# A change to a kernel

A Trainium2 kernel in raw Bass. Each change is traced through the code before it is run; then its result is given, and at the end why.

## The inputs

From the reference program:

~~~python
kernel_name = 'mk_prb_d2_jaxref_r8_669eb8'
~~~

The reference program's inputs, by name, type and shape:

~~~text
L0_attn_x: float32 [8, 256, 256]
L0_attn_Wqkv_w: float32 [288, 256]
L0_attn_Wqkv_b: float32 [288]
L0_attn_out_w: float32 [256, 256]
L0_attn_out_b: float32 [256]
L0_ffn_wq_gate: int32 [704, 256]
L0_ffn_s_gate: float32 [704]
L0_ffn_wq_up: int32 [704, 256]
L0_ffn_s_up: float32 [704]
L0_ffn_wq_down: int32 [256, 704]
L0_ffn_s_down: float32 [256]
L1_attn_wq_codes: float32 [256, 2048]
L1_attn_wq_scales: float32 [8, 2048]
L1_attn_bq: float32 [2048]
L1_attn_wk_codes: float32 [256, 2048]
L1_attn_wk_scales: float32 [8, 2048]
L1_attn_bk: float32 [2048]
L1_attn_wv_codes: float32 [256, 2048]
L1_attn_wv_scales: float32 [8, 2048]
L1_attn_bv: float32 [2048]
L1_attn_wo_codes: float32 [2048, 256]
L1_attn_wo_scales: float32 [64, 256]
L1_attn_bo: float32 [256]
L1_ffn_gate_w: float32 [16, 256]
L1_ffn_w1: float32 [16, 176, 256]
L1_ffn_w2: float32 [16, 256, 176]
L1_ffn_w3: float32 [16, 176, 256]
L1_ffn_sw1: float32 [352, 256]
L1_ffn_sw2: float32 [256, 352]
L1_ffn_sw3: float32 [352, 256]
~~~

## The kernel

This version passes the check below. Parts that the changes do not touch are left out, as marked.

~~~python
from contextlib import ExitStack
import numpy as np
import concourse.bass as bass
from concourse import mybir
F32 = mybir.dt.float32
R32 = mybir.dt.float32r
I32 = mybir.dt.int32
U32 = mybir.dt.uint32
ALU = mybir.AluOpType
ACT = mybir.ActivationFunctionType
AX = mybir.AxisListType
ds = bass.ds
P = 128
SEQS, SEQ, D = 8, 256, 256
TOKENS = SEQS * SEQ
DC = D // P
PAIR = 2 * SEQ
TURNS = TOKENS // PAIR
TP = PAIR // P
EPS = 1e-5
HEADS0, HD0 = 16, 16
QKV0 = D + 2 * HD0
# ... lines 23 to 25 left out
HEADS1, HD1 = 16, 128
FEAT = HEADS1 * HD1
# ... lines 28 to 30 left out
REP = P // HD0
SMALL = DC + 1 + 2 * len(HT) + 2 * HD0
TILES = TOKENS // P
MASKED = -1.0e30
class Signal:
    def __init__(self, sem, per_turn=0, head=0):
        self.sem, self.per_turn, self.head = sem, per_turn, head
    def at(self, turn, n):
        return turn * self.per_turn + (self.head + n)
def stage_layer0(nc, ctx, dram):
    QW = D + P + HD0
    V_AT = P - HD0
# ... lines 43 to 46 left out
    def sem(name):
        return ctx.enter_context(nc.semaphore(name))
# ... lines 49 to 52 left out
    columns = sb("columns", [P, 3, HEADS1])
# ... lines 54 to 58 left out
    s_both = sb("sT", [P, 2, len(ST), PAIR], R32)
    sT = [s_both[:, i] for i in range(2)]
    q_both = s_both[:, :, 0:DC, :]
    qT = [q_both[:, i] for i in range(2)]
    region_late = nc.sbuf_base
    xn1T = [sb(f"xn1T{i}", [P, DC, PAIR], R32) for i in range(2)]
    gated_s = sb("gated_s", [P, 2, PAIR])
# ... lines 66 to 69 left out
    lgT = sb("lgT", [2 * EXPERTS, PAIR])
# ... lines 71 to 73 left out
    xnT = [sb(f"xnT{i}", [P, DC, PAIR], R32) for i in range(2)]
# ... lines 75 to 77 left out
    gated = sb("gated", [P, 2, PAIR])
# ... lines 79 to 83 left out
    q3 = sb("q3", [P, 2, HEADS0 // DC, SEQ], R32)
    x1 = [sb("x1_even", [P, TP, D]), x1_odd]
    k3 = sb("k3", [P, 2, DC, SEQ], R32)
    codes = sb("codes", [P, AHEAD, PC])
    scales = sb("scales", [P, AHEAD, PC])
    assert nc.sbuf_base <= region_heads + 4 * HEADS0 * PAIR
    nc.sbuf_base = region_heads + 4 * HEADS0 * PAIR
# ... lines 91 to 93 left out
    hT = [sb(f"hT{i}", [P, len(HT), PAIR], R32) for i in range(2)]
# ... lines 95 to 100 left out
    w_v = sb("w_v_l0", [P, DC, 2, HD0], R32)
# ... lines 102 to 104 left out
    bv = small[:, SMALL - 2 * HD0:].rearrange("p (i d) -> p i d", i=2)
# ... lines 106 to 114 left out
    vf = sb("vf", [P, 2, 2, HD0])
    neg_max = sb("neg_max", [P, 2, 4])
    sums = sb("sums", [P, TP, HEADS0])
# ... lines 118 to 139 left out
    ps_s = [psum(f"ps_s{i}") for i in range(2)]
    ps_t = psum("ps_t")
    ps_c = psum("ps_c")
    ps_b = psum("ps_b0")
    DC_HEADS = HEADS0 // DC
    def heads_of(j, nj):
        return [c * DC_HEADS + j + a for a in range(nj) for c in range(DC)]
    turn_units = []
    for s in range(2):
        turn_units += [(s, 0, j, 2) for j in range(0, DC_HEADS, 2)]
        turn_units += [(s, 1, j, 1) for j in range(DC_HEADS)]
    NU = len(turn_units)
    units = [(p, *u) for p in range(TURNS) for u in turn_units]
    ALL = len(units)
# ... lines 154 to 161 left out
    BANKED = len(BACK[0]) - 1
# ... lines 163 to 188 left out
        for n, at in enumerate(BACK_AT[p]):
            back_at.setdefault(b + at, []).append((p, n))
    for g, item in ctx_at.items():
# ... lines 192 to 195 left out
    NI = len(order)
# ... lines 197 to 199 left out
    LAST = NI - 3
# ... lines 201 to 216 left out
    qkv_parts = [(raw_qkv[:, :, 0:D], [w[:, :, 0:D] for w in w_qkv], HD0 ** -0.5),
# ... lines 218 to 221 left out
                  *[(raw_s13[:, c, :], [w[:, c, :] for w in w_s13]) for c in range(DC)]]
    OUT_WEIGHTS, LATE_AT, LATE_LOADS = 1, 5, 6
    own = sem("dve_own")
    x_half, x_got = sem("x_half"), sem("x_got")
    qkv_in, gate_up_in, ob_in, late_in = (sem(n) for n in ("qkv_in", "gate_up_in", "ob_in", "late_in"))
    biased, scaled = sem("biased"), sem("scaled")
    filled, const_ok, pads_zero = (sem(n) for n in ("filled", "const_ok", "pads_zero"))
    qkv_high, qkv_ready, small_ok, consts_r = sem("qkv_high"), sem("qkv_ready"), sem("small_ok"), sem("consts_r")
# ... lines 230 to 235 stand in the diff
    item_full = Signal(sem("item_full"))
    item_act = Signal(sem("item_act"))
    item_done = Signal(sem("item_done"), head=len(ps_m))
    q_out = [sem(f"q_out{s}") for s in range(2)]
    q3_got = [sem(f"q3_got{s}") for s in range(2)]
    s_full = Signal(sem("s_full"))
    max_ok = Signal(sem("max_ok"))
    p_ok = Signal(sem("p_ok"), head=2)
# ... lines 244 to 267 left out
    w_out = [Signal(sem(f"w_out{i}"), 32, 32) for i in range(2)]
    def sync(sp):
# ... lines 270 to 274 left out
        def chunk(n):
            m, half, h = n // CHUNKS, n % CHUNKS // (CHUNKS // 2), n % (CHUNKS // 2) * (PC // HD1)
# ... lines 277 to 280 left out
            for i in range(2):
                sp.dma_start(dram["w_head"][m, h:h + PC // HD1, :, i * D + half * HD1:i * D + (half + 1) * HD1].rearrange("h p n -> p h n"),
                             parts[i][:, n % 2, :].bitcast(F32).rearrange("p (h n) -> p h n", n=HD1)).then_inc(w_out[n % 2].sem, 16)
# ... lines 284 to 287 left out
        def store_q(p, c):
            sp.wait_ge(item_done.sem, item_done.at(0, number["q", p, c] + 1))
            if p:
                sp.wait_ge(q3_got[1], 64 * p)
            for s in range(2):
                sp.dma_start(dram["q_scr"][s, c].rearrange("i p t -> p i t"),
                             q_both[:, :, c, s * SEQ:(s + 1) * SEQ].bitcast(F32)).then_inc(q_out[s], 16)
        def load_q(p, s):
# ... lines 296 to 306 stand in the diff
            for i in range(2):
                sp.dma_start(dram["xn1T"][2 * p + i], xn1T[i][:].bitcast(F32).rearrange("p c n -> p (c n)")).then_inc(xT_out.sem, 16)
        def store_sum(p):
            sp.wait_ge(b_done.sem, b_done.at(0, back_count(p, BACK[p].index(PAIRS[-1]) + 1)))
            sp.dma_start(dram["x1"][p], x1[p % 2][:].rearrange("p t n -> p (t n)")).then_inc(x1_out.sem, 16)
        def store_logits(p):
            sp.wait_ge(b_done.sem, b_done.at(0, back_count(p, BACK[p].index(("logit", 0)) + 1)))
# ... lines 314 to 324 left out
        for i in range(2):
            sp.sem_inc(w_out[i].sem, 32)
# ... lines 327 to 359 left out
        for i in range(2):
            sp.wait_ge(w_out[i].sem, w_out[i].at(TURNS * CHUNKS // 2, 0))
        return store_normed, store_logits, store_sum
    def gpsimd(pool):
# ... lines 364 to 380 left out
        def split(n):
            b, a = n % 2, n % AHEAD
            pool.wait_ge(w_in[a].sem, w_in[a].at(n // AHEAD + 1, 0))
            pool.wait_ge(w_out[b].sem, w_out[b].at(n // 2, 0))
            if n < CHUNKS:
                pool.tensor_scalar(scales[:, a, :], scales[:, a, :], HD1 ** -0.5, None, ALU.mult).then_inc(scaled, 1)
# ... lines 387 to 395 left out
        def lows(items):
            for kind, p, i in items:
# ... lines 398 to 427 left out
    def scalar(act):
        act.sem_inc(p_ok.sem, 2)
        def exps(g):
# ... lines 431 to 433 left out
            for a, h in enumerate(heads_of(j, nj)):
                last = act.activation(probs[:, g % 3, a * w:(a + 1) * w], ps_s[g % 2][:, a * w:(a + 1) * w], ACT.Exp,
                                      bias=neg_max[:, g % 2, a:a + 1], scale=1.0,
                                      accum_out=sums[:, 2 * s + t, h:h + 1])
            last.then_inc(p_ok.sem, 1)
        def high_probs(g):
            act.wait_ge(t_full.sem, t_full.at(0, g + 1))
            act.wait_ge(pv_ok.sem, pv_ok.at(0, g - 1))
            act.activation(pT[0][:, g % 2, :], ps_t[:], ACT.Copy).then_inc(t_high.sem, 1)
        def high_of(item, dst, src, bias=None):
            act.wait_ge(item_full.sem, item_full.at(0, number[item] + 1))
            if bias is None:
                act.activation(dst, src, ACT.Copy).then_inc(item_act.sem, 1)
            else:
                act.activation(dst, src, ACT.Identity, bias=bias).then_inc(item_act.sem, 1)
# ... lines 449 to 475 left out
        def early_item(item):
# ... lines 477 to 479 left out
            if kind == "q":
                high_of(item, qT[0][:, i, :], bank(item)[:], bq[:, i:i + 1])
            if kind == "kv":
                act.wait_ge(item_full.sem, item_full.at(0, number[item] + 1))
                act.activation(k3[0:P // DC, i, 0, :], bank(item)[0:P // DC, 0:SEQ], ACT.Identity, bias=bk[0:P // DC])
                act.activation(k3[P // DC:P, i, 1, :], bank(item)[P // DC:P, 0:SEQ], ACT.Identity, bias=bk[P // DC:P])\
# ... lines 486 to 499 left out
        def step(g):
            if 2 <= g < ALL + 2:
                high_probs(g - 2)
            if g < ALL:
                exps(g)
# ... lines 505 to 512 left out
            if g in sums_at:
                p, i = sums_at[g]
                act.wait_ge(rinv_ok.sem, rinv_ok.at(0, TP * p + i + 1))
                act.activation(rinv_wide[:].rearrange("p (h d) -> p h d", h=HEADS0),
                               rinv[:].unsqueeze(2).to_broadcast([P, HEADS0, HD0]), ACT.Copy).then_inc(wide_ok.sem, 1)
# ... lines 518 to 539 left out
    def vector(dve):
# ... lines 541 to 545 left out
        def count(ins):
            linked[0] += 1
            ins.then_inc(own, 1)
        def settle():
            dve.wait_ge(own, linked[0])
# ... lines 551 to 569 left out
        def low_of(item, dst, src, high, bias=None):
            dve.wait_ge(item_act.sem, item_act.at(0, act_number[item] + 1))
            if bias is None:
                dve.tensor_tensor(dst, src, high.bitcast(F32), ALU.subtract).then_inc(item_done.sem, 1)
            else:
                dve.scalar_tensor_tensor(out=dst, in0=src, scalar=bias, in1=high.bitcast(F32), op0=ALU.add,
# ... lines 576 to 617 left out
        def keys_values(item):
            s, out = item[2], bank(item)
            dve.wait_ge(item_act.sem, item_act.at(0, act_number[item] + 1))
            for c in range(DC):
                low_rows = slice(c * P // DC + 2 * HD0, (c + 1) * P // DC)
                dve.scalar_tensor_tensor(out=k3[low_rows, s, c, :], in0=out[low_rows, 0:SEQ], scalar=bk[low_rows],
                                         in1=k3[low_rows, s, c, :].bitcast(F32), op0=ALU.add, op1=ALU.subtract)
            by_part = out[:, SEQ:SEQ + 4 * HD0].rearrange("p (t i d) -> p i t d", t=2, i=2)
# ... lines 626 to 631 left out
        def early_item(item):
# ... lines 633 to 635 left out
            if kind == "q":
                low_of(item, qT[1][:, i, :], bank(item)[:], qT[0][:, i, :], bq[:, i:i + 1])
# ... lines 638 to 673 left out
        for n, (raw, (high, low), scale) in enumerate(qkv_parts):
            dve.wait_ge(qkv_high, n + 1)
            dve.scalar_tensor_tensor(out=low, in0=raw, scalar=scale, in1=high.bitcast(F32), op0=ALU.mult, op1=ALU.subtract)\
                .then_inc(qkv_ready, 1)
        dve.wait_ge(qkv_in, 32)
        dve.tensor_scalar(bq, bq, HD0 ** -0.5, None, ALU.mult).then_inc(small_ok, 1)
# ... lines 680 to 689 left out
        def step(g):
            if g < ALL:
                nh = DC * units[g][4]
                dve.wait_ge(s_full.sem, s_full.at(0, g + 1))
                dve.tensor_reduce(neg_max[:, g % 2, 0:nh], ps_s[g % 2][:].rearrange("p (h k) -> p h k", h=nh), AX.X,
                                  ALU.max, negate=True).then_inc(max_ok.sem, 1)
            if 2 <= g < ALL + 2:
                dve.wait_ge(t_high.sem, t_high.at(0, g - 1))
                dve.tensor_tensor(pT[1][:, g % 2, :], ps_t[:], pT[0][:, g % 2, :].bitcast(F32), ALU.subtract)\
# ... lines 699 to 702 left out
            if g in sums_at:
                p, i = sums_at[g]
                dve.wait_ge(p_ok.sem, p_ok.at(0, p * NU + group_end[i] + 1))
                dve.reciprocal(rinv[:], sums[:, i, :]).then_inc(rinv_ok.sem, 1)
# ... lines 707 to 711 left out
            if g in ln_at:
                p, half = ln_at[g]
                own_half = slice(half * TP // 2, (half + 1) * TP // 2)
                normalise(half * TP // 2, tiles_of(x_in[:, p % 2])[own_half], tiles_of(xn)[own_half], ln_done)
# ... lines 716 to 735 left out
            if LATE_AT < g <= LATE_AT + len(late_parts):
                n = g - LATE_AT - 1
                raw, (high, low) = late_parts[n]
                dve.wait_ge(late_high, n + 1)
                dve.tensor_tensor(low, raw, high.bitcast(F32), ALU.subtract).then_inc(late_ready, 1)
# ... lines 741 to 743 left out
    def tensor(pe):
        pe.sem_inc(pv_ok.sem, 2)
        def product3(out, lhs, rhs, start, stop):
            for n, (i, j) in enumerate(((0, 0), (0, 1), (1, 0))):
                last = pe.matmul(out, lhs[i], rhs[j], start=start and n == 0, stop=stop and n == 2, skip_group_check=True)
            return last
        def shared(p, n):
# ... lines 751 to 761 left out
            if kind == "ffs":
                at = (i % 2) * SHARED + ST[i // 2]
                for c in range(DC):
                    last = product3(out[:], [w[:, c, at:at + P] for w in w_s13], [x[:, c, :] for x in xn1T],
# ... lines 766 to 770 left out
            else:
                for t in range(2):
                    for m in range(len(ST)):
                        last = product3(out[:, t * D:(t + 1) * D], [x[:, m, (2 * i + t) * P:(2 * i + t + 1) * P] for x in sT],
# ... lines 775 to 782 left out
        def full(last):
            last.then_inc(item_full.sem, 1)
        def scores(g):
            p, s, t, j, nj = units[g]
            nh, w = DC * nj, (t + 1) * P
            out = ps_s[g % 2]
            if g == 0:
                pe.wait_ge(consts_r, 2)
# ... lines 791 to 796 stand in the diff
            for a in range(nj):
                last = pe.matmul(out[:, a * DC * w:(a + 1) * DC * w].rearrange("p (c k) -> p c k", c=DC),
                                 q3[:, s, j + a, t * P:(t + 1) * P], k3[:, s, :, 0:w],
                                 start=False, stop=(a == nj - 1), skip_group_check=True)
            last.then_inc(s_full.sem, 1)
        def transposes(g):
            pe.wait_ge(p_ok.sem, p_ok.at(0, g + 1))
            pe.wait_ge(t_low.sem, t_low.at(0, g))
            for b in range(4):
                last = pe.transpose(ps_t[:, b * P:(b + 1) * P], probs[:, g % 3, b * P:(b + 1) * P], ident[:])
            last.then_inc(t_full.sem, 1)
        def context(g):
# ... lines 809 to 812 left out
            for a in range(nj):
                at = V_AT - (j + a) * HD0
                for k in range(t + 1):
                    high, low = (x[:, g % 2, :].rearrange("q (a c k n) -> q a k c n", a=nj, c=DC, k=t + 1)[:, a, k] for x in pT)
                    vh, vl = (v_wide[:, (i * TP + 2 * s + k) * P + at:][:, 0:P] for i in range(2))
                    first, end = j + a + k == 0, (j + a == DC_HEADS - 1 and k == t)
                    out = ps_c[:, 0:D].rearrange("q (c n) -> q c n", c=DC)
                    pe.matmul(out, vh, high, start=first, stop=False, skip_group_check=True)
                    pe.matmul(out, vh, low, start=False, stop=False, skip_group_check=True)
                    last = pe.matmul(out, vl, high, start=False, stop=end, skip_group_check=True)
            last.then_inc(pv_ok.sem, 1)
        def item_work(item):
# ... lines 825 to 850 left out
            if kind == "q":
                for c in range(DC):
                    last = product3(out[:], [w[:, c, i * P:(i + 1) * P] for w in w_qkv], [x[:, c, :] for x in xnT],
                                    c == 0, c == DC - 1)
            if kind == "kv":
                for c in range(DC):
                    product3(out[:, 0:SEQ], [w[:, c, D:D + P] for w in w_qkv],
                             [x[:, c, i * SEQ:(i + 1) * SEQ] for x in xnT], c == 0, False)
                for t in range(2):
                    for c in range(DC):
                        for a in range(2):
                            last = pe.matmul(out[:, SEQ + t * 2 * HD0:SEQ + (t + 1) * 2 * HD0],
# ... lines 863 to 877 left out
            if kind == "out":
                for c in range(DC):
                    product3(out[:, 0:D], [x[:, i, c, :] for x in cT], [w[:, c, :] for w in w_o], c == 0, False)
# ... lines 881 to 894 left out
        def step(g):
            if g < ALL:
                scores(g)
# ... lines 898 to 911 left out
    return dict(sync=sync, gpsimd=gpsimd, scalar=scalar, vector=vector, tensor=tensor, steps=ALL, flushed=END,
                banks=(ps_m, ps_s, ps_t, ps_c, ps_b), ident=ident, columns=columns, neg_max=neg_max_a, sums=sums_a,
                regions=(region_back, region_main, region_heads, region_top),
                items=(item_done.sem, item_done.at(0, LAST), item_done.at(0, LAST + 1), item_done.at(0, NI)),
                exps=(p_ok.sem, p_ok.at(0, ALL)), halves=(t_low.sem, t_low.at(0, ALL)),
                back=(b_done.sem, b_done.at(0, BANKED * TURNS)),
# ... lines 918 to 926 left out
def stage_second(nc, ctx, dram, layer):
    H = HEADS1
    G = TURNS * H
    FIRST_EXPERT = 16
# ... lines 931 to 935 left out
    DOWN = 2 * D
    V_PIECES = ((0, 2), (2, 6), (6, 10), (10, H))
    O_PIECES = ((0, 4), (4, 8), (8, 12), (12, H))
    def phase(n):
        kind = "XDHU"[n % 4]
        j = (n - {"X": 0, "U": 3, "H": 6, "D": 9}[kind]) // 4
        return (kind, j) if 0 <= j < SLOT_TILES else (None, 0)
# ... lines 943 to 950 stand in the diff
    def sb(name, shape, dt=F32):
        return nc.alloc_sbuf_tensor(name, shape, dt)
    def sem(name):
        return ctx.enter_context(nc.semaphore(name))
    region_back, region_main, region_heads, region_top = layer["regions"]
    ident, columns, neg_max, sums = layer["ident"], layer["columns"], layer["neg_max"], layer["sums"]
    nc.sbuf_base = region_main
    w_qk = [sb(f"w_qk{a}", [P, 2, W_HEAD], R32) for a in range(2)]
    xT = [[sb(f"xTa0_{i}", [P, DC, PAIR], R32) for i in range(2)]]
    w_v = [sb(f"w_v{i}", [P, DC, FEAT], R32) for i in range(2)]
    assert nc.sbuf_base == region_heads
    qT = [sb(f"qTa{i}", [P, PAIR], R32) for i in range(2)]
    kT = [sb(f"kTa{i}", [P, PAIR], R32) for i in range(2)]
    v = [sb(f"v{i}", [P, TP, 2 * HD1], R32) for i in range(2)]
    probs = sb("probs_a", [P, 2, 2, SEQ])
    pT = [sb(f"pTa{i}", [P, 2, 512], R32) for i in range(2)]
    oT = [sb(f"oT{i}", [P, PAIR], R32) for i in range(2)]
    xT.append([sb(f"xTa1_{i}", [P, DC, PAIR], R32) for i in range(2)])
    w_out = [sb(f"w_out{i}", [P, 2, H // 2 * D], R32) for i in range(2)]
# ... lines 970 to 972 left out
    xe = sb("xe", [P, TILES, D])
# ... lines 974 to 977 left out
    slots = [sb(f"slot{k}", [P, TILES], I32) for k in range(TOP_K)]
# ... lines 979 to 1001 left out
    before = sb("before", [P, P], R32)
# ... lines 1003 to 1018 left out
    (bank_q, bank_k, bank_y), ps_s, ps_t0, ps_t1, ps_y0 = layer["banks"]
    ps_t, ps_y = [ps_t0, ps_t1], [ps_y0, bank_y]
    SLOT_BANK = (ps_s[0], ps_s[1], bank_q, bank_q, ps_t[1], ps_t[1], ps_s[0], ps_s[1], ps_s[0], ps_s[1], bank_k, ps_t[1])
# ... lines 1022 to 1025 left out
    o_got = [sem(f"o_got{i}") for i in range(len(O_PIECES))]
# ... lines 1027 to 1029 left out
    q_full, k_full, o_full, v_full, y_done = sem("q_full"), sem("k_full"), sem("o_full"), sem("v_full"), sem("y_done")
    q_high, k_high, v_high, o_high = sem("q_high"), sem("k_high"), sem("v_high"), sem("o_high")
    q_done, k_done, v_done, o_done = sem("q_done"), sem("k_done"), sem("v_done"), sem("o_done")
    s_full, max_ok, exp_ok, rinv_ok, p_ok = sem("sa_full"), sem("maxa_ok"), sem("exp_ok"), sem("rinv_aok"), sem("pa_ok")
    t_full, t_high, t_low = sem("ta_full"), sem("ta_high"), sem("ta_low")
    bo_ok, xo_ok, xe_ok, x2_out = sem("bo_ok"), sem("xo_ok"), sem("xe_ok"), sem("x2_out")
# ... lines 1036 to 1038 left out
    turned, lg_taken, shifted, exp_done, own = sem("turned_r"), sem("lg_taken"), sem("shifted"), sem("exp_done"), sem("own_r")
# ... lines 1040 to 1052 left out
    def _(sp):
        store_normed, store_logits, store_sum = layer["sync"](sp)
        def load_head(g):
            sp.dma_start(w_qk[g % 2][:].bitcast(F32), dram["w_head"][0:2, g % H].rearrange("m p n -> p m n")).then_inc(w_got[g % 2], 16)
# ... lines 1057 to 1059 left out
        def resident(to, m, h0, h1, got):
            for i in range(2):
                for c in range(DC):
                    at = i * D + c * HD1
                    sp.dma_start(to[i][:, c, h0 * HD1:h1 * HD1].bitcast(F32).rearrange("p (h n) -> p h n", n=HD1),
                                 dram["w_head"][m, h0:h1, :, at:at + HD1].rearrange("h p n -> p h n")).then_inc(got, 16)
# ... lines 1066 to 1090 left out
        def store(u):
            sp.dma_start(dram["out"].rearrange("(u t p) n -> u p t n", t=TP, p=P)[u], xe[:, u * TP:(u + 1) * TP, :]).then_inc(x2_out, 16)
        sp.dma_start(columns[:], dram["b_columns"]).then_inc(cols_got, 16)
# ... lines 1094 to 1097 left out
        for g in range(G):
            if g + 2 < G:
                sp.wait_ge(k_full, g + 1)
                load_head(g + 2)
            if g == 0:
                store_normed(TURNS - 1)
                sp.wait_ge(layer["items"][0], layer["items"][3])
                resident(w_out, 3, *O_PIECES[0], o_got[0])
                resident(w_v, 2, *V_PIECES[1], v_got[1])
            if g == 1:
                store_logits(TURNS - 1)
                sp.wait_ge(*layer["logits_out"])
                sp.dma_start(lgT[:].rearrange("p (u n) -> p u n", u=TURNS), dram["logits"].rearrange("u p n -> p u n")).then_inc(lg_got, 16)
                resident(w_out, 3, *O_PIECES[1], o_got[1])
# ... lines 1112 to 1114 left out
            if g == 3:
                resident(w_out, 3, *O_PIECES[2], o_got[2])
            if g == 4:
                resident(w_v, 2, *V_PIECES[3], v_got[3])
            if g == 5:
                resident(w_out, 3, *O_PIECES[3], o_got[3])
            if g == 6:
                sp.wait_ge(*layer["normed_out"])
                sp.wait_ge(*layer["turned_out"])
                sp.dma_start(rows[:].rearrange("p (u t) n -> p u (t n)", u=TURNS), dram["xn1"].rearrange("u p n -> p u n")).then_inc(rows_got, 16)
            if g == 7:
                sp.wait_ge(*layer["sums_out"])
                sp.wait_ge(turned, 1)
                sp.dma_start(bo[:], dram["bo"].rearrange("(a n) -> a n", a=1).partition_broadcast(P)).then_inc(xe_got, 16)
                sp.dma_start(xe[:].rearrange("p (u t) n -> p u (t n)", u=TURNS), dram["x1"].rearrange("u p n -> p u n")).then_inc(xe_got, 16)
            if g % H == H // 2 and g // H + 1 < TURNS:
                if g >= H:
                    sp.wait_ge(v_full, g // H * H)
                load_x(g // H + 1)
            if g == FIRST_EXPERT - 2:
                sp.wait_ge(expert_ok, 1)
                for j in range(2):
                    load_up(j)
                    load_down(j)
                sp.wait_ge(sent, 16 * TILES * TOP_K)
                for j in range(3):
                    load_rows(j)
            if g >= FIRST_EXPERT:
                for i in range(6):
# ... lines 1144 to 1153 stand in the diff
        pool.wait_ge(*layer["back"])
        pool.memset(before_f[:], 1.0).then_inc(made, 1)
        pool.memset(all_f[:], 1.0).then_inc(made, 1)
        pool.iota(falling[:], [[-1, EXPERTS]], base=EXPERTS, channel_multiplier=0, allow_small_or_imprecise_dtypes=True)\
            .then_inc(made, 1)
        pool.iota(tile_no[:], [[1, SLOT_TILES]], base=0, channel_multiplier=0, allow_small_or_imprecise_dtypes=True)\
            .then_inc(made, 1)
        pool.wait_ge(made, 4)
# ... lines 1162 to 1170 left out
        for t in range(TILES):
            pool.tensor_tensor(xe[:, t, :], xe[:, t, :], bo[:], ALU.add).then_inc(bo_ok, 1)
# ... lines 1173 to 1196 left out
        for t in range(TILES):
            if t % TP == 0 and t // TP < TURNS - 1:
                pool.wait_ge(xo_ok, 2 * (t // TP + 1))
# ... lines 1200 to 1203 left out
            for k in range(TOP_K):
# ... lines 1205 to 1207 left out
                pool.tensor_tensor(xe[:, t, :], xe[:, t, :], ex[k][:, t % RING, :], ALU.add).then_inc(xe_ok, 1)
# ... lines 1209 to 1213 left out
    def _(act):
        l0_step = layer["scalar"](act)
        l0_step(layer["steps"])
# ... lines 1217 to 1222 left out
        def after_slot(n):
# ... lines 1224 to 1230 left out
            if kind == "H":
# ... lines 1232 to 1245 left out
        for g in range(G + 1):
            now, back, odd, h = g < G, g >= 1, g % 2, g % H
            E = FIRST_EXPERT <= g < G
            if now:
                act.wait_ge(q_full, g + 1)
                act.activation(qT[0][:], bank_q[:], ACT.Identity, bias=columns[:, 0, h:h + 1]).then_inc(q_high, 1)
                if E:
                    after_slot(slot(g, 0))
                flush(l0_step, g, 0)
                act.wait_ge(k_full, g + 1)
                act.activation(kT[0][:], bank_k[:], ACT.Identity, bias=columns[:, 1, h:h + 1]).then_inc(k_high, 1)
                if E:
                    after_slot(slot(g, 1))
                flush(l0_step, g, 1)
            if back:
                for s in range(2):
                    act.wait_ge(t_full, 2 * (g - 1) + s + 1)
                    act.activation(pT[0][:, s, :], ps_t[s][:], ACT.Copy).then_inc(t_high, 1)
# ... lines 1264 to 1269 stand in the diff
                    after_slot(slot(g, 3))
                flush(l0_step, g, 3)
            if now:
                for s in range(2):
                    act.wait_ge(max_ok, 2 * g + s + 1)
                    for t in range(2):
                        last = act.activation(probs[:, s, t, :], ps_s[s][:, t * SEQ:(t + 1) * SEQ], ACT.Exp,
                                              bias=neg_max[:, s, t:t + 1], scale=1.0, accum_out=sums[:, s, t:t + 1])
                    last.then_inc(exp_ok, 1)
                if E:
                    after_slot(slot(g, 4 if odd else 3))
                flush(l0_step, g, 4 if odd else 3)
# ... lines 1282 to 1289 stand in the diff
            if now and not odd:
                take_v(g)
                if E:
                    after_slot(slot(g, 5))
                flush(l0_step, g, 5)
            if g == FIRST_ROUTE:
                act.wait_ge(made, 5)
                act.activation(before[:], before_f[:], ACT.Copy).then_inc(cast, 1)
# ... lines 1298 to 1301 left out
            if g == FIRST_EXPERT - 1:
                weight_high(0)
    @block.vector
    def _(dve):
        l0_step = layer["vector"](dve)
        dve.wait_ge(cols_got, 16)
        dve.tensor_scalar(columns[:, 0, :], columns[:, 0, :], HD1 ** -0.5, None, ALU.mult).then_inc(cols_ok, 1)
        def low(dst, src, high, bias, signal):
            dve.scalar_tensor_tensor(out=dst, in0=src, scalar=bias, in1=high.bitcast(F32), op0=ALU.add,
                                     op1=ALU.subtract).then_inc(signal, 1)
        def after_slot(n):
# ... lines 1313 to 1329 left out
            if kind == "H":
# ... lines 1331 to 1341 left out
        def link(ins):
            steps[0] += 1
            ins.then_inc(own, 1)
            dve.wait_ge(own, steps[0])
# ... lines 1346 to 1350 left out
        ps_lg = ps_t[1][:].rearrange("p (t i e) -> p t i e", t=TILES, i=2)
# ... lines 1352 to 1375 left out
        def routing(part):
# ... lines 1377 to 1397 left out
            if part == 7:
                dve.wait_ge(summed, 1)
                link(dve.tensor_copy(flat(rank), ps_t[1][:, 0:n_rank]))
                dve.tensor_copy(flat(totals[0]), ps_t[1][:, n_rank:2 * n_rank]).then_inc(rank_taken, 1)
# ... lines 1402 to 1433 left out
        l0_step(layer["steps"])
        for g in range(G + 2):
            now, back, odd, h = g < G, 1 <= g <= G, g % 2, g % H
            E = FIRST_EXPERT <= g < G
            if now:
                dve.wait_ge(q_high, g + 1)
                low(qT[1][:], bank_q[:], qT[0][:], columns[:, 0, h:h + 1], q_done)
                if E:
                    after_slot(slot(g, 0))
                flush(l0_step, g, 0)
                dve.wait_ge(k_high, g + 1)
                low(kT[1][:], bank_k[:], kT[0][:], columns[:, 1, h:h + 1], k_done)
                if E:
                    after_slot(slot(g, 1))
                flush(l0_step, g, 1)
            if back:
                for s in range(2):
                    dve.wait_ge(t_high, 2 * (g - 1) + s + 1)
                    dve.tensor_tensor(pT[1][:, s, :], ps_t[s][:], pT[0][:, s, :].bitcast(F32), ALU.subtract).then_inc(t_low, 1)
# ... lines 1453 to 1468 stand in the diff
            if now:
                for s in range(2):
                    dve.wait_ge(s_full, 2 * g + s + 1)
                    dve.tensor_reduce(neg_max[:, s, :], ps_s[s][:].rearrange("p (t k) -> p t k", t=2), AX.X, ALU.max,
                                      negate=True).then_inc(max_ok, 1)
                if FIRST_ROUTE <= g <= LAST_ROUTE:
                    routing(2 * (g - FIRST_ROUTE))
                for s in range(2):
                    dve.wait_ge(exp_ok, 2 * g + s + 1)
                    dve.reciprocal(ps_s[s][:, 0:2], sums[:, s, :]).then_inc(rinv_ok, 1)
                    dve.wait_ge(rinv_ok, 2 * g + s + 1)
                    dve.tensor_tensor(probs[:, s], probs[:, s], ps_s[s][:, 0:2].unsqueeze(2).to_broadcast([P, 2, SEQ]), ALU.mult)\
                        .then_inc(p_ok, 1)
                if E:
                    after_slot(slot(g, 4 if odd else 3))
                flush(l0_step, g, 4 if odd else 3)
# ... lines 1485 to 1492 stand in the diff
            if now and not odd:
                take_v(g)
                flush(l0_step, g, 5)
            if g == FIRST_ROUTE - 1:
                take_logits()
            if FIRST_ROUTE <= g < LAST_ROUTE:
                routing(2 * (g - FIRST_ROUTE) + 1)
    @block.tensor
    def _(pe):
        def product3(out, lhs, rhs, start, stop):
            for n, (i, j) in enumerate(((0, 0), (0, 1), (1, 0))):
                last = pe.matmul(out, lhs[i], rhs[j], start=start and n == 0, stop=stop and n == 2, skip_group_check=True)
            return last
        def project(out, g, m, signal):
            for c in range(DC):
                w = [w_qk[g % 2][:, m, i * D + c * HD1:i * D + (c + 1) * HD1] for i in range(2)]
                last = product3(out[:], w, [x[:, c, :] for x in xT[g // H % 2]], c == 0, c == DC - 1)
            last.then_inc(signal, 1)
        def project_v(g):
            a, pair = g % 2, g % H // 2 * 2
            if a:
                pe.wait_ge(q_done, g + 1)
            else:
                pe.wait_ge(k_done, g + 1)
            if g < H:
# ... lines 1518 to 1520 left out
            for n in range(2):
                t = 2 * a + n
                for c in range(DC):
                    last = product3((bank_k, bank_q)[a][:, n * 2 * HD1:(n + 1) * 2 * HD1], [x[:, c, t * P:(t + 1) * P] for x in xT[g // H % 2]],
                                    [w[:, c, pair * HD1:(pair + 2) * HD1] for w in w_v], c == 0, c == DC - 1)
            last.then_inc(v_full, 1)
        def released(n):
            kind, j = phase(n)
            if kind == "X":
                pe.wait_ge(ex_low, j + 1)
            if kind == "U":
                pe.wait_ge(h_ok, 2 * (j + 1))
            if kind == "H":
                pe.wait_ge(h_low, 2 * (j + 1))
            if kind == "D":
                pe.wait_ge(y_ok, j + 1)
        loaded = {}
        def expert_phase(n):
# ... lines 1539 to 1545 left out
            if kind == "U":
                pe.wait_ge(ex_low, j + 1)
                pe.wait_ge(up_ok, j + 1)
                for c in range(DC):
                    last = product3(out[:, 0:2 * INTER], [x[:, c * P:(c + 1) * P] for x in xeT],
                                    [w[:, j % 2, c * 2 * INTER:(c + 1) * 2 * INTER] for w in we_up], c == 0, c == DC - 1)
                last.then_inc(u_full, 1)
            if kind == "H":
                pe.wait_ge(h_ok, 2 * (j + 1))
                for c in range(2):
                    last = pe.transpose(out[:, c * P:(c + 1) * P], h_f[:, c * P:(c + 1) * P], ident[:])
                last.then_inc(h_full, 1)
            if kind == "D":
                pe.wait_ge(h_low, 2 * (j + 1))
                pe.wait_ge(down_ok, j + 1)
                product3(out[:, 0:D], [x[:, 0:P] for x in hT], [w[:, j % 2, 0:D] for w in we_down], True, False)
# ... lines 1562 to 1567 stand in the diff
            now, back, odd, h = g < G, 1 <= g <= G, g % 2, g % H
            E = FIRST_EXPERT <= g < G
            if now:
                if h == 0:
                    pe.wait_ge(x_got[g // H % 2], 32 * (g // H // 2 + 1))
                pe.wait_ge(w_got[odd], 16 * (g // 2 + 1))
                if g - 1 - odd >= 0:
                    pe.wait_ge(v_done, g - odd)
                if E and odd:
                    released(slot(g - 1, 3))
                if g == 0:
                    pe.wait_ge(layer["items"][0], layer["items"][1])
                project(bank_q, g, 0, q_full)
                if E:
                    pe.wait_ge(p_ok, 2 * (g - 1) + 1)
                    expert_phase(slot(g, 0))
                flush(l0_step, g, 0)
                if g - 2 + odd >= 0:
                    pe.wait_ge(v_done, g - 1 + odd)
                if E and not odd:
                    released(slot(g - 1, 4))
                project(bank_k, g, 1, k_full)
                if E:
                    pe.wait_ge(p_ok, 2 * (g - 1) + 2)
                    expert_phase(slot(g, 1))
                flush(l0_step, g, 1)
            if back:
                for s in range(2):
                    pe.wait_ge(p_ok, 2 * (g - 1) + s + 1)
                    if g >= 2:
                        pe.wait_ge(t_low, 2 * (g - 2) + s + 1)
                        if s == 0:
                            pe.wait_ge(o_done, g - 1)
                    if g == 1 and s == 0:
                        pe.wait_ge(*layer["halves"])
                    if g == 1 and s == 1:
                        pe.wait_ge(layer["items"][0], layer["items"][2])
                    if s == 1:
# ... lines 1606 to 1609 left out
                        if g > FIRST_EXPERT:
                            released(slot(g - 1, 5))
                    for k in range(2):
                        for t in range(2):
                            last = pe.transpose(ps_t[s][:, (2 * k + t) * P:(2 * k + t + 1) * P],
                                                probs[:, s, t, k * P:(k + 1) * P], ident[:])
                    last.then_inc(t_full, 1)
            if E:
                if odd:
                    released(slot(g, 0))
                else:
                    pe.wait_ge(q_done, g + 1)
                expert_phase(slot(g, 2))
            flush(l0_step, g, 2)
            if now and odd:
                project_v(g)
                if E:
# ... lines 1627 to 1663 stand in the diff
                    released(slot(g, 2))
                    expert_phase(slot(g, 3))
                flush(l0_step, g, 4 if odd else 3)
            if back:
                b = 1 - odd
                pe.wait_ge(v_done, g + odd)
# ... lines 1670 to 1677 stand in the diff
                    for t in range(TILES):
                        last = pe.transpose(ps_t[1][:, t * 2 * EXPERTS:(t + 1) * 2 * EXPERTS], lgT[:, t * P:(t + 1) * P],
                                            ident[0:2 * EXPERTS, 0:2 * EXPERTS])
                    last.then_inc(turned, 1)
                if g == RANK_STEP:
                    pe.wait_ge(cast, 2)
                    pe.wait_ge(chosen_ok, 1)
                    n = TILES * EXPERTS
                    marks = chosen[:].rearrange("p t e -> p (t e)")
                    pe.matmul(ps_t[1][:, 0:n], before[:], marks, start=True, stop=True, skip_group_check=True)
                    pe.matmul(ps_t[1][:, n:2 * n], ones[:], marks, start=True, stop=True, skip_group_check=True).then_inc(summed, 1)
            if E and odd:
                expert_phase(slot(g, 5))
            if E and not odd:
                expert_phase(slot(g, 4))
            flush(l0_step, g, 5 if odd else 4)
            if now and not odd:
                project_v(g)
                if E:
                    released(slot(g, 4))
                    expert_phase(slot(g, 5))
                flush(l0_step, g, 5)
def program(nc, dram):
    for name, shape, dt in (
        ("q_scr", [2, DC, 2, P, SEQ], F32),
        ("xn1", [TURNS, P, TP * D], F32),
        ("xn1T", [2 * TURNS, P, DC * PAIR], F32),
# ... lines 1705 to 1708 left out
        ("logits", [TURNS, 2 * EXPERTS, PAIR], F32),
    ):
        dram[name] = nc.dram_tensor("d_" + name, shape, dt, kind="Internal").ap()
# ... lines 1712 to 1715 left out
def kernel(**inputs):
# ... lines 1717 to 1733 left out
    q_order = _np.arange(D).reshape(DC, HEADS0 // DC, HD0).transpose(0, 2, 1).reshape(D)
    wqkv, bqkv = _np.concatenate([wqkv[:, q_order], wqkv[:, D:]], 1), _np.concatenate([bqkv[q_order], bqkv[D:]])
    laid = {
        "x": g("L0_attn_x").reshape(TOKENS, D),
        "w_qkv": chunked(_np.concatenate([wqkv[:, 0:D], _np.tile(wqkv[:, D:D + HD0], (1, REP)), wqkv[:, D + HD0:]], 1)),
        "small": _np.concatenate([bqkv[0:D].reshape(DC, P).T, _np.tile(bqkv[D:D + HD0], REP).reshape(P, 1),
                                  *[_np.stack([g(f"L0_ffn_s_{n}")[at:at + P] for at in HT], 1) for n in ("gate", "up")],
                                  _np.tile(bqkv[D + HD0:], (P, 2))], 1),
# ... lines 1742 to 1748 left out
        "b_columns": _np.stack([g(f"L1_attn_b{m}").reshape(HEADS1, HD1).T for m in "qkv"], 1), "bo": g("L1_attn_bo"),
# ... lines 1750 to 1756 left out
    arrays, dram = {}, {}
    for name, a in laid.items():
        a = _np.ascontiguousarray(a)
        arrays[f"in_{name}"] = a
        dram[name] = nc.dram_tensor(f"in_{name}", a.shape, _mybir.dt.from_np(a.dtype), kind="ExternalInput").ap()
# ... lines 1762 to 1767 left out
~~~

## The check

Each version is built for the chip and then run in the instruction-level simulator with its race detector on. The run must end, and the outputs must be finite and agree with the reference within bounds. A version can fail by a data race, a semaphore race, a deadlock, NaN or inf, wrong values, a read of memory that it has not written, or a refusal by the build. The simulator fills memory that was never written with NaN and refuses most reads of bytes that still belong to an earlier tile.

## Change 1, to the kernel above

~~~diff
--- before.py
+++ after.py
@@ -230,6 +230,7 @@
     gate_up_ready, down_ready, late_high, late_ready = sem("gate_up_ready"), sem("down_ready"), sem("late_high"), sem("late_ready")
     var_ok = sem("var_ok")
     zero_ok = sem("zero_ok")
+    q3_rest = sem("q3_rest")
     cleared = sem("cleared")
     rstd_ok = sem("rstd_ok")
     ln_done = sem("ln_done")
@@ -296,11 +297,14 @@
             sp.wait_ge(q_out[s], 16 * DC * (p + 1))
             if p:
                 sp.wait_ge(s_full.sem, s_full.at(0, (p - 1) * NU + (s + 1) * NU // 2))
-            for c in range(DC):
-                for a in range(2):
-                    at = (2 * c + a) * 2 * HD0
-                    sp.dma_start(q3[at:at + 2 * HD0, s].bitcast(F32).rearrange("p j t -> p (j t)"),
-                                 dram["q_scr"][s, c].rearrange("i (d j) t -> (i d) (j t)", d=HD0)).then_inc(q3_got[s], 16)
+            parts_of = [(0, DC_HEADS)] if p or s else [(0, DC_HEADS // 2), (DC_HEADS // 2, DC_HEADS)]
+            for j0, j1 in parts_of:
+                for c in range(DC):
+                    for a in range(2):
+                        at = (2 * c + a) * 2 * HD0
+                        sp.dma_start(q3[at:at + 2 * HD0, s, j0:j1].bitcast(F32).rearrange("p j t -> p (j t)"),
+                                     dram["q_scr"][s, c].rearrange("i (d j) t -> (i d) (j t)", d=HD0)[:, j0 * SEQ:j1 * SEQ])\
+                            .then_inc(q3_rest if j0 else q3_got[s], 16)
         def store_normed(p):
             sp.wait_ge(item_done.sem, item_done.at(0, number["norm", p, TP - 1] + 1))
             sp.dma_start(dram["xn1"][p], xn1[:].rearrange("p t n -> p (t n)")).then_inc(xn1_out.sem, 16)
@@ -791,6 +795,8 @@
             if t == 0 and j == 0:
                 pe.wait_ge(item_done.sem, item_done.at(0, number["kv", p, s] + 1))
                 pe.wait_ge(q3_got[s], 64 * (p + 1))
+            if g == DC_HEADS // 4:
+                pe.wait_ge(q3_rest, 64)
             pe.wait_ge(p_ok.sem, p_ok.at(0, g - 1))
             by_head = out[:].rearrange("p (h k) -> p h k", h=nh)
             pe.matmul(by_head[:, :, t * P:w], ident_r[:], mask_r[:].unsqueeze(1).to_broadcast([P, nh, P]), start=True, stop=False, skip_group_check=True)
@@ -943,8 +949,9 @@
     def slot(g, i):
         return 12 * ((g - FIRST_EXPERT) // 2) + 6 * (g % 2) + i
     FLUSH = {(0, 0): (1,), (0, 1): (2,), (0, 3): (3,), (0, 5): (4,), (1, 0): (5,), (1, 1): (6,), (1, 2): (7,), (1, 3): (8,),
-             (1, 4): (9,), (1, 5): (10,), (2, 0): (11, 12), (2, 1): (13, 14), (2, 2): (15, 16, 17)}
+             (1, 4): (9,), (1, 5): (10,), (2, 0): (11, 12), (2, 1): (13, 14), (2, 2): (15,), (2, "sums"): (16, 17)}
     assert layer["steps"] + 18 == layer["flushed"]
+    SCORES_FIRST = (2, G - 1)
     def flush(step, g, i):
         for n in FLUSH.get((g, i), ()):
             step(layer["steps"] + n)
@@ -1144,10 +1151,13 @@
                     after_slot(slot(g, i))
         for u in range(TURNS):
             sp.wait_ge(xe_ok, TP * TOP_K * (u + 1))
-            if u == TURNS - 1:
-                sp.wait_ge(xo_ok, 2 * TURNS)
-            store(u)
-        sp.wait_ge(x2_out, 16 * TURNS)
+            if u < TURNS - 1:
+                store(u)
+        for b in range(2):
+            at = (TURNS - 1) * TP + 2 * b
+            sp.wait_ge(xo_ok, 2 * TURNS - 1 + b)
+            sp.dma_start(dram["out"][at * P:(at + 2) * P, :].rearrange("(t p) n -> p t n", p=P), xe[:, at:at + 2, :]).then_inc(x2_out, 16)
+        sp.wait_ge(x2_out, 16 * (TURNS + 1))
     @block.gpsimd
     def _(pool):
         layer["gpsimd"](pool)
@@ -1264,6 +1274,7 @@
             if E:
                 after_slot(slot(g, 2))
             flush(l0_step, g, 2)
+            flush(l0_step, g, "sums")
             if now and odd:
                 take_v(g)
                 if E:
@@ -1282,8 +1293,11 @@
             if E and not odd:
                 after_slot(slot(g, 4))
             if back:
-                act.wait_ge(o_full, g)
-                act.activation(oT[0][:], ps_t[0][:], ACT.Identity, bias=columns[:, 2, (g - 1) % H:(g - 1) % H + 1]).then_inc(o_high, 1)
+                for s in range(2 if g == G else 1):
+                    own = slice(s * SEQ, (s + 1) * SEQ) if g == G else slice(0, PAIR)
+                    act.wait_ge(o_full, g + s)
+                    act.activation(oT[0][:, own], ps_t[s][:, own], ACT.Identity, bias=columns[:, 2, (g - 1) % H:(g - 1) % H + 1])\
+                        .then_inc(o_high, 1)
             if E and odd:
                 after_slot(slot(g, 5))
             flush(l0_step, g, 5 if odd else 4)
@@ -1453,16 +1467,17 @@
             if E:
                 after_slot(slot(g, 2))
             flush(l0_step, g, 2)
+            flush(l0_step, g, "sums")
             if now and odd:
                 take_v(g)
                 flush(l0_step, g, 3)
             if g >= H and h == 1:
                 u = g // H - 1
-                dve.wait_ge(y_done, H * (u + 1))
                 dve.wait_ge(bo_ok, TILES)
                 if u == TURNS - 1:
                     dve.wait_ge(xe_ok, TOP_K * TILES)
                 for b in range(2):
+                    dve.wait_ge(y_done, H * (u + 1) + (b if u == TURNS - 1 else 0))
                     at = u * TP + 2 * b
                     dve.tensor_tensor(xe[:, at:at + 2, :].rearrange("p t n -> p (t n)"),
                                       xe[:, at:at + 2, :].rearrange("p t n -> p (t n)"), ps_y[b][:], ALU.add).then_inc(xo_ok, 1)
@@ -1485,8 +1500,10 @@
             if E and not odd:
                 after_slot(slot(g, 4))
             if back:
-                dve.wait_ge(o_high, g)
-                low(oT[1][:], ps_t[0][:], oT[0][:], columns[:, 2, (g - 1) % H:(g - 1) % H + 1], o_done)
+                for s in range(2 if g == G else 1):
+                    own_half = slice(s * SEQ, (s + 1) * SEQ) if g == G else slice(0, PAIR)
+                    dve.wait_ge(o_high, g + s)
+                    low(oT[1][:, own_half], ps_t[s][:, own_half], oT[0][:, own_half], columns[:, 2, (g - 1) % H:(g - 1) % H + 1], o_done)
             if E and odd:
                 after_slot(slot(g, 5))
             flush(l0_step, g, 5 if odd else 4)
@@ -1562,6 +1579,43 @@
                 for n, w in enumerate(we_down):
                     last = pe.matmul(out[:, 0:D], hT[0][:, P:2 * P], w[:, j % 2, D:DOWN], start=False, stop=n == 1, skip_group_check=True)
                 last.then_inc(d_full, 1)
+        def outputs(g):
+            y = g - 2
+            if y < G - 1:
+                pe.wait_ge(o_done, y + 1)
+            if y < H and y % 2 == 0 and y // 2 < len(O_PIECES):
+                pe.wait_ge(o_got[y // 2], 64)
+            if y == 0:
+                pe.wait_ge(*layer["back"])
+                pe.wait_ge(layer["items"][0], layer["items"][3])
+            if y % H == 0 and y:
+                pe.wait_ge(xo_ok, 2 * (y // H))
+            for t in range(TP):
+                if y == G - 1 and t % 2 == 0:
+                    pe.wait_ge(o_done, G + t // 2)
+                last = product3(ps_y[t // 2][:, (t % 2) * D:(t % 2 + 1) * D], [o[:, t * P:(t + 1) * P] for o in oT],
+                                [w[:].rearrange("p c n -> p (c n)")[:, y % H * D:(y % H + 1) * D] for w in w_out],
+                                y % H == 0 and t % 2 == 0, y % H == H - 1 and t % 2 == 1)
+                if y == G - 1 and t == 1:
+                    last.then_inc(y_done, 1)
+            last.then_inc(y_done, 1)
+        def scores(g):
+            E, odd = g >= FIRST_EXPERT, g % 2
+            pe.wait_ge(k_done, g + 1)
+            if g == 0:
+                pe.wait_ge(*layer["exps"])
+            for s in range(2):
+                if g:
+                    pe.wait_ge(p_ok, 2 * (g - 1) + s + 1)
+                if E and odd:
+                    released(slot(g, 2 + s))
+                if E and not odd:
+                    released(slot(g, s))
+                for t in range(2):
+                    last = product3(ps_s[s][:, t * SEQ:(t + 1) * SEQ],
+                                    [x[:, (2 * s + t) * P:(2 * s + t + 1) * P] for x in qT],
+                                    [x[:, s * SEQ:(s + 1) * SEQ] for x in kT], True, True)
+                last.then_inc(s_full, 1)
         l0_step = layer["tensor"](pe)
         l0_step(layer["steps"])
         for g in range(G + 2):
@@ -1627,37 +1681,14 @@
                     released(slot(g, 1))
                     expert_phase(slot(g, 3))
                 flush(l0_step, g, 3)
+            if now and g in SCORES_FIRST:
+                scores(g)
+            flush(l0_step, g, "sums")
             if g >= 2:
-                y = g - 2
-                pe.wait_ge(o_done, y + 1)
-                if y < H and y % 2 == 0 and y // 2 < len(O_PIECES):
-                    pe.wait_ge(o_got[y // 2], 64)
-                if y == 0:
-                    pe.wait_ge(*layer["back"])
-                    pe.wait_ge(layer["items"][0], layer["items"][3])
-                if y % H == 0 and y:
-                    pe.wait_ge(xo_ok, 2 * (y // H))
-                for t in range(TP):
-                    last = product3(ps_y[t // 2][:, (t % 2) * D:(t % 2 + 1) * D], [o[:, t * P:(t + 1) * P] for o in oT],
-                                    [w[:].rearrange("p c n -> p (c n)")[:, y % H * D:(y % H + 1) * D] for w in w_out],
-                                    y % H == 0 and t % 2 == 0, y % H == H - 1 and t % 2 == 1)
-                last.then_inc(y_done, 1)
+                outputs(g)
+            if now and g not in SCORES_FIRST:
+                scores(g)
             if now:
-                pe.wait_ge(k_done, g + 1)
-                if g == 0:
-                    pe.wait_ge(*layer["exps"])
-                for s in range(2):
-                    if g:
-                        pe.wait_ge(p_ok, 2 * (g - 1) + s + 1)
-                    if E and odd:
-                        released(slot(g, 2 + s))
-                    if E and not odd:
-                        released(slot(g, s))
-                    for t in range(2):
-                        last = product3(ps_s[s][:, t * SEQ:(t + 1) * SEQ],
-                                        [x[:, (2 * s + t) * P:(2 * s + t + 1) * P] for x in qT],
-                                        [x[:, s * SEQ:(s + 1) * SEQ] for x in kT], True, True)
-                    last.then_inc(s_full, 1)
                 if E and odd:
                     expert_phase(slot(g, 4))
                 if E and not odd:
@@ -1670,8 +1701,10 @@
                 for s in range(2):
                     pe.wait_ge(t_low, 2 * (g - 1) + s + 1)
                     for k in range(2):
-                        last = product3(ps_t[0][:, s * SEQ:(s + 1) * SEQ], [x[:, 2 * s + k, b * HD1:(b + 1) * HD1] for x in v],
+                        last = product3(ps_t[s if g == G else 0][:, s * SEQ:(s + 1) * SEQ], [x[:, 2 * s + k, b * HD1:(b + 1) * HD1] for x in v],
                                         [x[:, s, k * SEQ:(k + 1) * SEQ] for x in pT], k == 0, k == 1)
+                    if g == G and s == 0:
+                        last.then_inc(o_full, 1)
                 last.then_inc(o_full, 1)
                 if g == FIRST_ROUTE - 1:
                     pe.wait_ge(lg_got, 16)
~~~

### Trace

1. Hunks in order.
 - New semaphore `q3_rest`.
 - `load_q` splits the first load (p=0, s=0) into two j ranges of `q3`; the second range signals `q3_rest`.
 - Layer-0 `scores` waits on `q3_rest` at one unit.
 - `FLUSH` moves steps 16 and 17 to key `(2, "sums")`; `SCORES_FIRST` is added.
 - Sync stores the last turn in two pieces (`xo_ok`, `x2_out`).
 - Scalar and vector each gain a "sums" flush.
 - At g=G, scalar and vector process `oT` in halves (`o_full`, `o_high`, `o_done`, bank `ps_t[1]`).
 - Vector's `y_done` wait moves into the b loop.
 - Tensor gains `outputs` and `scores`, reordered for g=2 and g=63; at g=G the second half goes to `ps_t[1]`.

2. Constants: TOKENS=2048, PAIR=512, TURNS=4, TP=4, DC=2, DC_HEADS=8, H=16, G=64, TILES=16.

3. Are the `q3` pieces shaped and addressed correctly? For (0,0), `parts_of` is (0,4),(4,8). The destination is 32 partitions by 4·256 contiguous elements. The source view `(i d) (j t)` is 32 by 2048; i steps 128·256=32768 and d steps 8·256=2048, with 16·2048=32768, so the merge holds. The column slice 0:1024 or 1024:2048 matches. DRAM and SBUF sizes agree.

4. Counts: four DMAs of the first range give `q3_got[0]`=64, and four of the second give `q3_rest`=64. For every other (p,s), j0=0 and all four go to `q3_got[s]`, so `64 * (p + 1)` still holds. A full 64 from four DMAs means all landed; the Trainium skill's DMA page warns only about intermediate counts.

5. Does any matmul read j≥4 before `q3_rest`? Units for s=0, t=0 are j=0,2,4,6 at g=0,1,2,3, each reading j and j+1. g=0 and g=1 read j 0 to 3. `DC_HEADS // 4` is 2, so the wait precedes the j=4 read, and later units follow on the same queue. The first reader of each half is covered.

6. Does the second load still finish before its source or destination is rewritten? `load_q(1,0)` waits `s_full` 0·24+12, past g=2. `store_q(1)` rewrites `q_scr` after `item_done` of the turn-1 q item, which orders the load if that item follows scores(2) on the tensor queue. The item schedule is left out. The earlier version relied on the same kind of link through g=0; a turn has 24 units, and nothing printed places that item in the first two.

7. Flush: tensor, scalar and vector each call `flush(l0_step, g, "sums")` once per g. At g=2 scalar and vector run 15, then 16, 17, exactly as before. Only the tensor order changes: 15, scores(2), 16, 17, outputs(2).

8. Can scores(2) and steps 16–17 block each other? scores(2) waits `k_done` 3, which vector gives earlier in g=2, and `p_ok` 3 and 4, given in g=1. None needs step 16 or 17. Vector then waits in 16–17 for tensor work issued after scores(2), then reads `s_full`. There is no cycle. outputs(2), with y=0, waits on `layer["back"]` and `items[3]`; tensor has already issued 16 and 17, so those can complete. scores(2) writes only `ps_s`, used by this layer since g=0 under `layer["exps"]`, and reads `qT`, `kT`.

9. g=63, odd, E true: scores(63) waits `k_done` 64, `p_ok` for 62 and `released(slot(63,2))`, `released(slot(63,3))`. Those phases were issued before scores: phase 2 after the transposes, and phase 3 in the `now and odd` branch. Slots 8 and 9 are `ps_s[0]`, `ps_s[1]`, the right banks. Slots mod 4 give X and D, drained by `ex_low` and `y_ok`; neither depends on outputs(63), because vector's `h == 1` block is not at 63. outputs(63) reads `oT` for y=61 before the new `o_full` 63, so `oT` is not overwritten early.

10. g=64, tensor: transposes fill both `ps_t` banks. For s=0, `t_low` 127 precedes writing `ps_t[0]`. For s=1, `t_low` 128 precedes writing `ps_t[1]` columns 256:512; vector's subtract waited on scalar's copy, so both readers of `ps_t[1]` are finished. The transposes' `released(slot(g - 1, 5))` covers any expert use of that bank left by the step before. Each half opens its accumulation with k==0 in its own bank, so no open group is cleared.

11. `o_full`: 63 after g=63, then 64 after s=0 and 65 after s=1. Scalar waits 64 and 65. `o_high` climbs to 64, 65; vector waits 64, 65; `o_done` climbs to 64, 65. Could engines share a bank? Scalar reads `ps_t[0]` after `o_full` 64 while tensor writes `ps_t[1]`. Vector reads `ps_t[0]` after `o_high` 64 while scalar reads `ps_t[1]`. The PSUM page's bank rule is respected. `oT` overwrites follow outputs(64) through `o_full`, as matmuls complete in program order by the TensorE page.

12. Does scalar's local `own = slice(...)` hide the semaphore `own`? It makes `own` local to that function. Printed uses of the semaphore are in vector's `link`, and vector's new name is `own_half`. Scalar's bodies at 1217 to 1245 are partly left out; no printed scalar line uses it.

13. g=65, y=63: no first `o_done` wait. t=0 waits 64, t=2 waits 65; t=0,1 read `oT` columns 0:256 and t=2,3 read 256:512, matching the halves. `y_done` is 63 beforehand, 64 after t=1, 65 after t=3. Vector at g=65, u=3 waits 64+b. b=0 reads `ps_y[0]` while tensor writes `ps_y[1]`, another bank. For u<3 both waits are H·(u+1), as before. y=16 still waits `xo_ok` 2, given by vector at g=17.

14. Final store: three `store(u)` give 48, two pieces give 80 = 16·5. `xo_ok` for u=3 becomes 7 then 8, and sync waits 7 and 8. Vector waited `xe_ok` TOP_K·TILES, so pool's adds precede. Rows at·128 with at=12, 14 match `(u t p)`. Stores for u<3 need DVE's sums, which pool awaited through `xo_ok` before its `xe_ok` increments.

15. Weighing: every printed count matches its wait and each moved read has a line before it. The riskiest new access is the write of `ps_t[1]` at g=G, closed by `pe.wait_ge(t_low, 2 * (g - 1) + s + 1)`. Residual doubt lies in the left-out item schedule (step 6) and scalar lines (step 12). The forecast is a pass.

Verdict before the run: it passes the check (chance of passing: 88 in 100).

### Result

The version passed the check. It also gave the right result on a Trainium2 chip.

## Why change 1 passed

A near version failed with a semaphore race:

~~~text
SemaphoreRace: PE (I-9932) waits for semaphore $130 q3_got0 >= 64, which can be met by SP (I-76) (incremented it to 16), SP (I-77) (incremented it to 32), SP (I-78) (incremented it to 48), SP (I-79) (incremented it to 64) and also by SP (I-80) (incremented it to 80), SP (I-81) (incremented it to 96), SP (I-82) (incremented it to 112), SP (I-83) (incremented it to 128): on hardware the wait may pass after either.
~~~

From that version to this one (the hunks that bear on the fault; 7 others are left out):

~~~diff
--- before.py
+++ after.py
@@ -231,4 +231,5 @@
     var_ok = sem("var_ok")
     zero_ok = sem("zero_ok")
+    q3_rest = sem("q3_rest")
     cleared = sem("cleared")
     rstd_ok = sem("rstd_ok")
@@ -304,5 +305,5 @@
                         sp.dma_start(q3[at:at + 2 * HD0, s, j0:j1].bitcast(F32).rearrange("p j t -> p (j t)"),
                                      dram["q_scr"][s, c].rearrange("i (d j) t -> (i d) (j t)", d=HD0)[:, j0 * SEQ:j1 * SEQ])\
-                            .then_inc(q3_got[s], 16)
+                            .then_inc(q3_rest if j0 else q3_got[s], 16)
         def store_normed(p):
             sp.wait_ge(item_done.sem, item_done.at(0, number["norm", p, TP - 1] + 1))
@@ -794,7 +795,7 @@
             if t == 0 and j == 0:
                 pe.wait_ge(item_done.sem, item_done.at(0, number["kv", p, s] + 1))
-                pe.wait_ge(q3_got[s], 64 * (p + 1 + (p > 0 and s == 0)))
+                pe.wait_ge(q3_got[s], 64 * (p + 1))
             if g == DC_HEADS // 4:
-                pe.wait_ge(q3_got[0], 128)
+                pe.wait_ge(q3_rest, 64)
             pe.wait_ge(p_ok.sem, p_ok.at(0, g - 1))
             by_head = out[:].rearrange("p (h k) -> p h k", h=nh)
~~~

The place most easily broken is the split first load of `q3`. For p=0, s=0, `load_q` issues eight DMAs with nothing between the two groups of four. Layer-0 `scores(0)` waits `pe.wait_ge(q3_got[s], 64 * (p + 1))` and must mean the first four.

In the near version all eight incremented `q3_got[0]`. Its message shows that failure: PE (I-9932) waits for `q3_got0` >= 64, which SP (I-76) to (I-79) can meet, and also SP (I-80) to (I-83). The DMA page gives the mechanism: engines finish independently, so early completions of a later DMA can fill the count while an earlier one is still landing.

Here `.then_inc(q3_rest if j0 else q3_got[s], 16)` gives the second group its own semaphore. Each wait at 64 then needs every increment issued so far on its semaphore: four DMAs of 16. `if g == DC_HEADS // 4:` places the `q3_rest` wait at g=2, the first unit that reads j=4. Later loads again give 64 per turn to `q3_got[s]`, so `64 * (p + 1)` holds.

The halved last head adds further new waits (`o_full`, `o_high`, `o_done`, `y_done`, `xo_ok`); each matches its increments.

The trace in hindsight. The forecast was right. Step 4 decided it: four DMAs per semaphore, each wait needing all 64; step 5 placed the second wait before the j=4 read.

One clause of step 9 is not settled by the printed code: "Slots mod 4 give X and D, drained by `ex_low` and `y_ok`". slot(63,2) is 12·23+6+2=284 and slot(63,3) is 285; 284 % 4 = 0 is X, j=284/4=71, and 285 % 4 = 1 is D, j=(285−9)/4=69, so each kind holds only if its j is below `SLOT_TILES`, whose value is not printed; otherwise `phase` gives `None` and `released` waits for nothing, with no tile to drain. Step 9's banks 8 and 9 hold too. Step 4 counts rightly, but its remark that the DMA page "warns only about intermediate counts" is false: the page also warns of DMAs in flight that share one semaphore, which is the near version's fault. 

Step 6 rested on the left-out item schedule and step 12 on left-out scalar lines; the pass settles both for the simulator, and the chip run gave the right result.

To carry over. When one load is split into groups of DMAs that are in flight together and awaited separately, check that each group has its own semaphore, so that every wait needs all increments issued on it by then.
